# A change to a kernel

A Trainium2 kernel in raw Bass. Each change is traced through the code before it is run; then its result is given, and at the end why.

## The inputs

The reference program's inputs, by name, type and shape:

~~~text
x: float32 [384, 1024]
src: int32 [6528]
dst: int32 [6528]
edge_type_5: int32 [6528]
L0_gnn_edge_type_weights: float32 [4]
L0_gnn_wq: float32 [1024, 1024]
L0_gnn_bq: float32 [1024]
L0_gnn_wk: float32 [1024, 1024]
L0_gnn_bk: float32 [1024]
L0_gnn_wv: float32 [1024, 1024]
L0_gnn_bv: float32 [1024]
L0_gnn_wiq: float32 [1024, 1024]
L0_gnn_biq: float32 [1024]
L0_gnn_wik: float32 [1024, 1024]
L0_gnn_bik: float32 [1024]
L0_gnn_wiv: float32 [1024, 1024]
L0_gnn_biv: float32 [1024]
L0_gnn_wo: float32 [1024, 1024]
L0_gnn_bo: float32 [1024]
L0_ffn_clip_x: float32 [1]
L0_ffn_clip_down: float32 [1]
L0_ffn_w_gate: float32 [352, 1024]
L0_ffn_w_up: float32 [352, 1024]
L0_ffn_w_down: float32 [1024, 352]
~~~

## The kernel

This version passes the check below. Parts that the changes do not touch are left out, as marked.

~~~python
from contextlib import ExitStack
import concourse.bass as bass
from concourse import mybir
F32 = mybir.dt.float32
F32R = mybir.dt.float32r
BF16 = mybir.dt.bfloat16
F16 = mybir.dt.float16
I32 = mybir.dt.int32
I8 = mybir.dt.int8
ALU = mybir.AluOpType
ACT = mybir.ActivationFunctionType
X_AXIS = mybir.AxisListType.X
AXES = (X_AXIS, mybir.AxisListType.XY)
P = 128
N = 384
NT = N // P
C = 1024
KT = C // P
D = 64
HC = C // 2
# ... lines 21 to 25 left out
I_F = 352
I_TILES = [(0, P), (P, P), (2 * P, I_F - 2 * P)]
IT = len(I_TILES)
RING = 4
STAGE = 4
PIECES = [slice(q * C // 4, (q + 1) * C // 4) for q in range(4)]
# ... lines 32 to 46 left out
def gnn_ffn(nc, x, weights, biases, bias_o, edge_cols, edge_rows, edge_w, clips,
            w_gate_up, w_down, codes, out):
    with ExitStack() as ctx:
        def sb(name, shape, dt):
            return ctx.enter_context(nc.sbuf_tensor(name, shape, dt))
        def sem(name):
            return ctx.enter_context(nc.semaphore(name))
        X = sb("X", [P, NT, C], F32)
# ... lines 55 to 64 left out
        ROWS = [slice(h * D, h * D + D) for h in range(2)]
        VA = [sb(f"VA{h}", [P, NT, P], F32R) for h in range(2)]
        guT = sb("guT", [P, KT, 2 * I_F], BF16)
        wdN = sb("wdN", [P, KT, I_F], BF16)
# ... lines 69 to 73 left out
        bounds = sb("bounds", [P, 4], F32)
# ... lines 75 to 92 left out
        mv = sb("mv", [P, NT, 2], F32)
        rs = sb("rs", [P, 7, NT], F32)
        sums = sb("sums", [P, 3], F32)
        smx = sb("smx", [P, 4, 2 * NT], F32)
        wsc = sb("wsc", [P, 2, 4], F32)
        kinds = sb("kinds", [P, 4], F32)
        dsc = sb("dsc", [P, KT], F32)
        gmx = sb("gmx", [P, 13], F32)
        nmean = sb("nmean", [P, NT], F32)
        PS = ctx.enter_context(nc.psum_tensor("PS", [P, 8, HC], F32))
# ... lines 103 to 106 left out
            return 2 + h * NT + m if p < 7 else 2 + (h * NT + m) % 4
        INNER_V = ((7, 6, 5), (0, 1, 4))
        KEYS = 4
        gu_in = [V2[:, 0:2, HC:C], scratch[:, 0:C].rearrange("p (b c) -> p b c", b=2), V2[:, 0:2, 0:HC]]
        dn_in = [V2[:, 2, HC:HC + I_F], scratch[:, C:C + I_F], V2[:, 2, 0:I_F]]
        gu_half = [a.bitcast(F16).rearrange("p b (c two) -> p b c two", two=2)[:, :, :, 0] for a in gu_in]
        dn_half = [a.bitcast(F16).rearrange("p (c two) -> p c two", two=2)[:, :, 0] for a in dn_in]
        FFN_BUF = (2, 0, 1, 2, 0, 1, 0, 1)
        FFN_LANDED = (32, 32, 32, 48, 64, 64, 96, 80)
        SM = [scratch[:, h * NT * N:(h + 1) * NT * N].rearrange("p (t n) -> p t n", t=NT) for h in range(2)]
        mask = scratch[:, 2 * NT * N:3 * NT * N].rearrange("p (t n) -> p t n", t=NT)
        bo_bc = scratch[:, C + I_F:2 * C + I_F]
        at = KT * N // 2
        xqT = scratch[:, 0:at].bitcast(BF16).rearrange("p (k n) -> p k n", k=KT)
        hq = scratch[:, at:at + IT * N // 2].bitcast(BF16).rearrange("p (i n) -> p i n", i=IT)
        at += IT * N // 2
        units = [area.rearrange("p (k n) -> p k n", k=4)
                 for area in [V2[:, u // 2, u % 2 * HC:(u % 2 + 1) * HC] for u in range(4)]
                 + [stage[:, 1, u * HC:(u + 1) * HC] for u in range(2)]]
        unit_q = [unit[:, 0, :].bitcast(I8).rearrange("p (k n) -> p k n", k=4) for unit in units]
        sig, hid = V2[:, :, 0:N], V2[:, :, HC:HC + N]
        hid_q = [V2[:, i, C - P:C - P + N // 4].bitcast(I8) for i in range(IT)]
        down_t = [stage[:, 0:2, :].rearrange("p s c -> p (s c)")[:, n * N:(n + 1) * N] for n in range(4)]
        row_scale = scratch[:, 3 * C - HC:3 * C]
        row_part = [V2[:, m, 0:HC] for m in range(NT)]
        blank = scratch[:, 3 * C:3 * C + N].rearrange("p (a n) -> p a n", a=1)
        tables = [scratch[:, 0:NT * N], scratch[:, NT * N:2 * NT * N],
                  PT[0][0][:, :, :].rearrange("p t n -> p (t n)").bitcast(F32)]
        mask_flat = scratch[:, 2 * NT * N:3 * NT * N]
        gu_ps = PS[:, 2, :].bitcast(F16).rearrange("p (k i) -> p k i", k=KT)
        DN_BANK = (6, 2, 0)
        wdT = stage[:, 2:4, :].rearrange("p s c -> p (s c)").bitcast(BF16)[:, 0:IT * C].rearrange("p (i c) -> p i c", i=IT)
        def dn_ps(i):
# ... lines 140 to 145 stand in the diff
        def x_turned(k):
            return PS[:, k, 0:N].rearrange("p (m n) -> p m n", m=NT) if k < 7 else PS[:, 4:4 + NT, N:HC]
        xt_tile = [[XT[i][:, k, :].rearrange("p (m n) -> p m n", m=NT) for k in range(KT)] for i in range(2)]
        def wo_chunk(c):
            if c < RING:
                return [ring[i][:, c, :] for i in range(2)]
            area, at_c = (QT, (c - RING) * C) if c < 7 else (AT, 0)
            return [area[i][:, :, :].rearrange("p k n -> p (k n)")[:, at_c:at_c + C] for i in range(2)]
        def turned(hf, m):
            return PS[:, TURNED[hf][m], :].rearrange("p (k n) -> p k n", k=4)
        stage_in = [sem(f"stage_in{i}") for i in range(STAGE)]
        w_high = sem("w_high")
        w_low = sem("w_low")
        w_used = sem("w_used")
        x_in = [sem(f"x_in{i}") for i in range(NT)]
        edges_in = sem("edges_in")
        small_in = sem("small_in")
        bc_in = sem("bc_in")
        bo_added = sem("bo_added")
        consts = sem("consts")
        dve_chain = sem("dve_chain")
        act_chain = sem("act_chain")
        sums_in = sem("sums_in")
        var_ready = sem("var_ready")
        root_ready = sem("root_ready")
        y_ready = sem("y_ready")
        t_full = sem("t_full")
        t_high = sem("t_high")
        t_low = sem("t_low")
        proj_high = sem("proj_high")
        proj_low = sem("proj_low")
        acc_free = sem("acc_free")
        rows_ready = sem("rows_ready")
        cols_ready = sem("cols_ready")
        blank_ready = sem("blank_ready")
        kind_ready = sem("kind_ready")
        codes_blank = [sem(f"codes_blank{b}") for b in range(LISTS)]
        place_ready = sem("place_ready")
        scattered = [sem(f"scattered{b}") for b in range(LISTS)]
        code_back = [sem(f"code_back{b}") for b in range(LISTS)]
        pool_chain = sem("pool_chain")
        key_full = sem("key_full")
        key_used = sem("key_used")
        ffn_in = [sem(f"ffn_in{i}") for i in range(3)]
        iv_full = sem("iv_full")
        ffn_q = sem("ffn_q")
        ffn_full = sem("ffn_full")
        ffn_evac = sem("ffn_evac")
        down_packed = sem("down_packed")
        down_full = sem("down_full")
        down_ready = sem("down_ready")
        up_seen = sem("up_seen")
        s_full = [sem(f"s_full{h}") for h in range(2)]
        s_seen = sem("s_seen")
        s_free = sem("s_free")
        greatest_in = sem("greatest_in")
        exp_done = sem("exp_done")
        p_ready = sem("p_ready")
        vp_high = sem("vp_high")
        vp_seen = sem("vp_seen")
        vp_low = sem("vp_low")
        o_full = sem("o_full")
        o_high = sem("o_high")
        o_low = sem("o_low")
        soft_in = sem("soft_in")
        red_t = sem("red_t")
# ... lines 212 to 217 stand in the diff
        t_ready = sem("t_ready")
        y_scaled = sem("y_scaled")
        xq_ready = sem("xq_ready")
        yt_full = sem("yt_full")
        x_added = sem("x_added")
        scales_ready = sem("scales_ready")
        gu_full = sem("gu_full")
        sig_ready = sem("sig_ready")
        h_scale = sem("h_scale")
        ht_ready = sem("ht_ready")
        hq_ready = sem("hq_ready")
        d_full = sem("d_full")
        dsc_ready = sem("dsc_ready")
        d_scaled = sem("d_scaled")
        scale_turned = sem("scale_turned")
        scale_ready = sem("scale_ready")
        row_full = sem("row_full")
        row_scaled = sem("row_scaled")
        row_out = sem("row_out")
        back_full = sem("back_full")
        y_out = sem("y_out")
        out_done = sem("out_done")
        class Chain:
            def __init__(self, eng, s):
                self.eng, self.sem, self.n = eng, s, 0
            def link(self, ins):
                ins.then_inc(self.sem, 1)
                self.n = self.n + 1
            def join(self):
                self.eng.wait_ge(self.sem, self.n)
            def step(self, ins):
                self.link(ins)
# ... lines 250 to 252 left out
        def _(sp):
# ... lines 254 to 256 left out
            def load_ffn(s, taken):
# ... lines 258 to 261 left out
                if j < IT:
                    sp.dma_start(gu_in[buf], w_gate_up[IT * i + j:IT * i + j + 1, :, :].rearrange(
# ... lines 264 to 266 left out
            for t in range(NT):
                sp.dma_start(X[:, t, :], x[t * P:(t + 1) * P, :]).then_inc(x_in[t], 16)
# ... lines 269 to 304 left out
            for m in range(NT):
                sp.wait_ge(row_out, m + 1)
                sp.dma_start(out[m * P:(m + 1) * P, 0:HC], X[:, m, 0:HC]).then_inc(out_done, 16)
            sp.wait_ge(out_done, 16 * (NT + 2))
        @block.gpsimd
        def _(pool):
# ... lines 311 to 324 left out
            pool.memset(gmx[:, 4:4 + IT], 0.0)
# ... lines 326 to 341 left out
            chain.link(pool.tensor_copy(ecol[:, SRC, :], edges[:, 0, :]))
            chain.link(pool.tensor_copy(ecol[:, DST, :], edges[:, 1, :]))
            chain.step(pool.tensor_scalar(ecol[:, TYP, :], edges[:, 2, :], 4.0, -1.0, ALU.min, ALU.add))
            chain.link(pool.tensor_scalar(ecol[:, KEY, :], ecol[:, SRC, :], float(N), None, ALU.mult))
            chain.step(pool.tensor_scalar(ecol[:, NEG, :], ecol[:, TYP, :], 0.0, 4.0, ALU.is_lt, ALU.mult))
            chain.link(pool.tensor_tensor(ecol[:, KEY, :], ecol[:, KEY, :], ecol[:, DST, :], ALU.add))
            chain.step(pool.tensor_tensor(ecol[:, TYP, :], ecol[:, TYP, :], ecol[:, NEG, :], ALU.add))
            pool.sem_inc(cols_ready, 1)
            def edge_values():
                parts = (VAL, NEG, SPARE, SPARE + 1)
                pool.wait_ge(kind_ready, 1)
                for w, to in enumerate(parts):
                    chain.link(pool.tensor_scalar(ecol[:, to, :], ecol[:, TYP, :], float(w), ew[:, 5, w:w + 1],
                                                  ALU.is_equal, ALU.mult))
                chain.join()
                chain.link(pool.tensor_tensor(ecol[:, VAL, :], ecol[:, VAL, :], ecol[:, NEG, :], ALU.add))
                chain.step(pool.tensor_tensor(ecol[:, SPARE, :], ecol[:, SPARE, :], ecol[:, SPARE + 1, :], ALU.add))
                chain.step(pool.tensor_tensor(ecol[:, VAL, :], ecol[:, VAL, :], ecol[:, SPARE, :], ALU.add))
            def low(c, slot):
                pool.wait_ge(w_high, c + 1)
                for piece in PIECES:
                    ins = pool.tensor_tensor(ring[1][:, slot, piece], stage[:, slot % STAGE, piece],
                                             ring[0][:, slot, piece].bitcast(F32), ALU.subtract)
# ... lines 365 to 383 left out
            pool.wait_ge(ffn_full, 6)
            pool.wait_ge(down_packed, 8)
            for b in range(LISTS):
                pool.wait_ge(scattered[b], 16 * PER_LIST)
                pool.dma_start(tables[b].rearrange("p (m n) -> p m n", m=NT),
                               codes[b].rearrange("(m p n) -> p m n", m=NT, p=P)).then_inc(code_back[b], 16)
            pool.wait_ge(w_low, BACK)
            for c in range(BACK, CPAIR + 4):
                low(c, c % RING)
            def spare_low(c):
                pool.wait_ge(w_high, c + 1)
                high, low_part = wo_chunk(c - CO)
                pool.tensor_tensor(low_part, stage[:, c % STAGE, :], high.bitcast(F32), ALU.subtract).then_inc(w_low, 1)
            def pair_v(u):
                for h, r in enumerate(ROWS):
                    if u:
                        pool.wait_ge(o_full, 2 * u + h - 1)
                    pool.tensor_copy(VA[h][:, :, r], V2[:, :, u * P + h * D:u * P + h * D + D]).then_inc(vp_high, 1)
                    pool.wait_ge(vp_high, 2 * u + h + 1)
                    pool.sem_inc(vp_seen, 1)
                    pool.tensor_tensor(VA[h][:, :, ROWS[1 - h]], V2[:, :, u * P + h * D:u * P + h * D + D],
                                       VA[h][:, :, r].bitcast(F32), ALU.subtract).then_inc(vp_low, 1)
            pair_v(0)
            for c in range(CPAIR + 4, 40):
                low(c, c % RING)
            for u in range(5):
                pair_v(u + 1)
                for c in (40 + 2 * u, 41 + 2 * u):
                    low(c, c % RING)
            pair_v(6)
            low(50, 2)
            low(51, 3)
            spare_low(52)
# ... lines 417 to 422 stand in the diff
        @block.scalar
        def _(act):
            chain = Chain(act, act_chain)
            act.dma_start(edges[:, :, :], edge_cols).then_inc(edges_in, 16)
            act.dma_start(erow[:, :], edge_rows).then_inc(edges_in, 16)
            act.dma_start(bias[:, :], biases).then_inc(small_in, 16)
            act.dma_start(ew[:, 0, :], edge_w.rearrange("(a n) -> a n", a=1).to_broadcast([P, 4])
                          ).then_inc(small_in, 16)
            act.dma_start(clip[:, 0, :], clips.rearrange("(a n) -> a n", a=1).to_broadcast([P, 2])
                          ).then_inc(small_in, 16)
            act.wait_ge(consts, 11)
            chain.step(act.activation(rs[:, 6, :], kinds[:, 0:NT], ACT.Sqrt))
            def high(c2, c, slot):
                act.wait_ge(stage_in[slot % STAGE], 16 * (c2 + 1))
                act.wait_ge(w_used, c + 1)
                act.activation(ring[0][:, slot, :], stage[:, slot % STAGE, :], ACT.Copy).then_inc(w_high, 1)
            def spare_high(c):
                act.wait_ge(stage_in[c % STAGE], 16 * (c // STAGE + 1))
                act.wait_ge(w_used, RING + (CO if c == CHUNKS - 1 else CO - 1))
                act.activation(wo_chunk(c - CO)[0], stage[:, c % STAGE, :], ACT.Copy).then_inc(w_high, 1)
            def t_take(tau, bank, dst):
                act.wait_ge(t_full, tau + 1)
                act.activation(dst, PS[:, bank, 0:N], ACT.Copy).then_inc(t_high, 1)
            def root(var, m):
                act.activation(rs[:, 1, m:m + 1], var, ACT.Sqrt, scale=0.25, bias=eps[:, 0:1]).then_inc(root_ready, 1)
            act.wait_ge(var_ready, 1)
            root(mv[:, 0, 1:2], 0)
            act.wait_ge(x_in[1], 16)
            chain.step(act.activation(V2[:, 1, :], X[:, 1, :], ACT.Identity, accum_out=sums[:, 0:1]))
            chain.step(act.activation(sums[:, 1:2], sums[:, 0:1], ACT.Copy, scale=-1.0 / (ROOT_C * C)))
            act.activation(V2[:, 1, :], X[:, 1, :], ACT.Square, scale=1.0 / ROOT_C, bias=sums[:, 1:2],
                           accum_out=sums[:, 2:3]).then_inc(sums_in, 1)
            act.wait_ge(sums_in, 1)
            root(sums[:, 2:3], 1)
            act.wait_ge(var_ready, 2)
            root(mv[:, 2, 1:2], 2)
# ... lines 459 to 461 left out
            for n, k in enumerate(FIRST):
# ... lines 463 to 475 left out
            def ffn_take(s):
# ... lines 477 to 479 left out
                if j < IT:
                    i0, iw = I_TILES[j]
                    act.wait_ge(ffn_full, IT * i + j + 1)
                    act.activation(guT[:, :, I_F * i + i0:I_F * i + i0 + iw], gu_ps[:, :, 0:iw], ACT.Identity,
# ... lines 484 to 522 left out
            def exps(p, h):
                act.wait_ge(greatest_in, 2 * p + h + 1)
                for m in range(NT):
                    ins = act.activation(SM[h][:, m, :], SM[h][:, m, :], ACT.Exp, scale=-1.0,
                                         bias=smx[:, 0, h * NT + m:h * NT + m + 1],
                                         accum_out=smx[:, 2, h * NT + m:h * NT + m + 1])
                ins.then_inc(exp_done, 1)
            def o_take(u, h):
                r = slice(h * D, h * D + D)
# ... lines 532 to 588 left out
            for m in range(NT):
# ... lines 590 to 592 left out
                act.wait_ge(var_ready, 2 + m + 1)
                root(mv[:, m, 1:2], m)
                if m < NT - 1:
                    act.wait_ge(mean_ready, m + 1)
                    act.activation(V2[:, m, :], X[:, m, :], ACT.Identity, bias=nmean[:, m:m + 1]).then_inc(centred, 1)
# ... lines 598 to 602 left out
            for part in range(2):
                ks = slice(2 * part, 2 * part + 2)
                act.wait_ge(yt_full, 1)
                act.activation(unit_q[0][:, ks, :], turned(0, 0)[:, ks, :], ACT.Copy, scale=gmx[:, 11:12]
                               ).then_inc(t_ready, 1)
            for u in range(1, 2 * NT):
                hf, m = u // NT, u % NT
                act.wait_ge(yt_full, 2 * m + hf + 1)
                act.activation(unit_q[u], turned(hf, m), ACT.Copy, scale=gmx[:, 11:12]).then_inc(t_ready, 1)
            act.wait_ge(scales_ready, 1)
            for i, (_, iw) in enumerate(I_TILES):
                act.wait_ge(gu_full, 2 * i + 1)
                act.activation(sig[0:iw, i, :], PS[0:iw, GATE[i], 0:N], ACT.Silu,
                               scale=wsc[0:iw, 0, i:i + 1]).then_inc(sig_ready, 1)
            def down_take(i):
                iw = I_TILES[i][1]
                act.wait_ge(down_full, i + 1)
                act.activation(wdT[0:iw, i, :], dn_ps(i)[0:iw, :], ACT.Copy).then_inc(down_ready, 1)
# ... lines 621 to 623 left out
            for i, (_, iw) in enumerate(I_TILES[1:], 1):
                act.activation(hid_q[i][0:iw, :], hid[0:iw, i, :], ACT.Copy,
                               scale=gmx[0:iw, 12:13]).then_inc(ht_ready, 1)
            down_take(2)
            act.wait_ge(dsc_ready, 1)
            for n, j in enumerate(TURNED_BACK):
                act.wait_ge(d_full, n + 1)
                act.activation(down_t[n], PS[:, DOWN[0][n], 0:N], ACT.Copy, scale=dsc[:, j:j + 1]).then_inc(d_scaled, 1)
            for q in range(2):
                cs = slice(HC + 2 * q * P, HC + 2 * (q + 1) * P)
                act.wait_ge(y_out, 2 * q + 2)
                act.dma_start(out.rearrange("(m p) c -> p m c", p=P)[:, :, cs], X[:, :, cs]).then_inc(out_done, 16)
        @block.tensor
        def _(pe):
            pe.sem_inc(w_used, RING)
            pe.wait_ge(consts, 11)
            def keep_clock(n, columns=slice(0, N), bank=0):
# ... lines 641 to 643 left out
            spare_columns = slice(N, HC)
# ... lines 645 to 655 left out
            def passes(outs, lhs, rhs, start, stop):
                for n, (a, b) in enumerate(((0, 0), (0, 1), (1, 0))):
# ... lines 658 to 675 left out
            def ffn_turn(s):
                if s % 4 == IT:
                    return
                n = IT * (s // 4) + s % 4
# ... lines 680 to 682 left out
                buf, iw = FFN_BUF[s], I_TILES[s % 4][1]
                for k in range(KT):
                    ins = pe.transpose(gu_ps[:, k, 0:iw], gu_half[buf][0:iw, k // 4, k % 4 * P:(k % 4 + 1) * P],
                                       turner[0:iw, 0:iw])
# ... lines 687 to 696 left out
            def low_last(s):
# ... lines 698 to 709 left out
                for n, k in enumerate(FIRST):
# ... lines 711 to 765 left out
            def score(p, tiles):
                for m in tiles:
                    for n, (a, b) in enumerate(((0, 0), (0, 1), (1, 0))):
                        for h, r in enumerate(ROWS):
# ... lines 770 to 867 left out
            def output_last(g):
                if g:
                    pe.wait_ge(x_added, 4)
                cs = slice(g * HC // 2, (g + 1) * HC // 2)
                for j in range(4):
                    w = [chunk[:, :].rearrange("p (k o) -> p k o", k=2) for chunk in wo_chunk(4 + j)]
                    for k2 in range(2):
                        k = 2 * j + k2
                        ins = passes(PS[:, WO[2][1][g], cs], [XT[i][:, k, 2 * P:3 * P] for i in range(2)],
                                     [w[i][:, k2, cs] for i in range(2)], k == 0, k == KT - 1)
                ins.then_inc(wo_full, 1)
            def turn_y(m, hf):
                pe.wait_ge(y_scaled, m + 1 if m < NT - 1 else NT + hf)
                for k in range(4):
                    kc = 4 * hf + k
                    ins = pe.transpose(turned(hf, m)[:, k, :], V2[:, m, kc * P:(kc + 1) * P], ident[:, :])
                ins.then_inc(yt_full, 1)
            def spread_max(n, at_col, turns):
                pe.wait_ge(red_t, turns)
                pe.transpose(PS[:, RED[n], 0:P], gmx[:, at_col:at_col + 1].to_broadcast([P, P]), ident[:, :]
                             ).then_inc(red_b, 1)
            red_columns = slice(P, HC)
            turn_y(0, 0)
            turn_y(0, 1)
            output_last(0)
            output_last(1)
            pe.wait_ge(x_added, 2 * NT)
            for j in range(4):
                ins = pe.transpose(PS[:, SPREAD, j * P:(j + 1) * P], fsc[:, 1, j, 1:2].to_broadcast([P, P]), ident[:, :])
            ins.then_inc(scale_turned, 1)
            turn_y(1, 0)
            turn_y(1, 1)
            pe.wait_ge(x_added, 2 * NT)
            keep_clock(12, red_columns, RED[0])
            spread_max(0, 2, NT)
            turn_y(2, 0)
            pe.wait_ge(scale_ready, 1)
            keep_clock(2, red_columns, WO[2][1][0])
            turn_y(2, 1)
            def gate_up(g, i, ks, ms=slice(0, N)):
                i0, iw = I_TILES[i]
                for k in ks:
                    ins = pe.matmul(PS[0:iw, (GATE, UP)[g][i], ms], guT[:, k, g * I_F + i0:g * I_F + i0 + iw],
                                    xqT[:, k, ms], start=(k == 0 and ms.start == 0), stop=(k == KT - 1 and ms.stop == N),
                                    skip_group_check=True)
                return ins
            tile_columns = [slice(m * P, (m + 1) * P) for m in range(NT)]
            low_half, high_half = range(4), range(4, KT)
            for part in range(2):
                pe.wait_ge(xq_ready, part + 1)
                for i in range(IT):
                    if i == 2:
                        pe.wait_ge(t_ready, 2)
                    gate_up(0, i, low_half[2 * part:2 * part + 2], tile_columns[0])
            for i in range(2):
                pe.wait_ge(t_ready, i + 3)
                gate_up(1, i, low_half, tile_columns[0])
            pe.wait_ge(xq_ready, 3)
            for i in range(IT):
                gate_up(0, i, low_half, tile_columns[1])
            pe.wait_ge(t_ready, 5)
            gate_up(1, 2, low_half, tile_columns[0])
# ... lines 930 to 946 stand in the diff
                if i == 2:
                    pe.wait_ge(up_seen, 1)
                for s in range(KT):
                    ins = pe.transpose(dn_ps(i)[0:iw, s * P:(s + 1) * P], wdN[:, s, i0:i0 + iw], wide[:, 2 * P:3 * P])
                ins.then_inc(down_full, 1)
            spread_max(1, 8, NT + 1)
            pe.wait_ge(sig_ready, 2)
            keep_clock(9, red_columns, GATE[1])
            def down_in(i):
                pe.wait_ge(down_ready, max(i + 1, 2))
                pe.wait_ge(hq_ready, i + 1)
            def direct(m, i):
                iw = I_TILES[i][1]
                ins = pe.matmul(PS[:, DIRECT[m], :], hq[0:iw, i, m * P:(m + 1) * P], wdT[0:iw, i, 0:HC],
                                start=(i == 0), stop=(i == IT - 1), skip_group_check=True)
                if i == IT - 1:
                    ins.then_inc(row_full, 1)
            def down(n):
                j = TURNED_BACK[n]
                for i, (_, iw) in enumerate(I_TILES):
                    ins = pe.matmul(PS[:, DOWN[0][n], 0:N], wdT[0:iw, i, j * P:(j + 1) * P], hq[0:iw, i, :],
                                    start=(i == 0), stop=(i == IT - 1), skip_group_check=True)
                ins.then_inc(d_full, 1)
            def turn_back(n):
                pe.wait_ge(d_scaled, n + 1)
                if n:
                    pe.wait_ge(row_scaled, n)
                for m in range(NT):
                    ins = pe.transpose(PS[:, DOWN[1][n], m * P:(m + 1) * P], down_t[n][:, m * P:(m + 1) * P], ident[:, :])
                ins.then_inc(back_full, 1)
            for i in range(IT):
                down_in(i)
                for m in range(NT):
# ... lines 980 to 988 left out
        def _(dve):
# ... lines 990 to 992 left out
            def root_first(var, m):
                chain.link(dve.tensor_scalar(rs[:, 0, m:m + 1], var, LN_EPS, 0.25, ALU.add, ALU.mult))
            def root_turn(n, m):
                dve.wait_ge(root_ready, n)
                chain.link(dve.reciprocal(rs[:, 4, m:m + 1], rs[:, 1, m:m + 1]))
            def root_next(m):
                chain.link(dve.scalar_tensor_tensor(rs[:, 3, m:m + 1], rs[:, 4, m:m + 1], rs[:, 0, m:m + 1],
                                                    rs[:, 1, m:m + 1], ALU.mult, ALU.add))
            def root_last(m):
                chain.link(dve.reciprocal(rs[:, 2, m:m + 1], rs[:, 3, m:m + 1]))
            def norm(m, cs=slice(0, C)):
                dve.tensor_scalar(V2[:, m, cs], X[:, m, cs], mv[:, m, 0:1], rs[:, 2, m:m + 1],
                                  ALU.subtract, ALU.mult).then_inc(y_ready, 1)
            dve.wait_ge(x_in[0], 16)
            for g in range(2):
                chain.link(dve.bn_stats(stats[:, 0, g, :], X[:, 0, g * HC:(g + 1) * HC]))
            chain.join()
            dve.bn_aggr(mv[:, 0, :], stats[:, 0, :, :].rearrange("p a b -> p (a b)")).then_inc(var_ready, 1)
            dve.wait_ge(var_ready, 1)
            root_first(mv[:, 0, 1:2], 0)
            root_turn(1, 0)
            chain.join()
            root_next(0)
# ... lines 1016 to 1020 left out
            for g in range(2):
                chain.link(dve.bn_stats(stats[:, 2, g, :], X[:, 2, g * HC:(g + 1) * HC]))
            dve.wait_ge(sums_in, 1)
            root_first(sums[:, 2:3], 1)
            chain.link(dve.tensor_scalar(mv[:, 1, 0:1], sums[:, 1:2], -ROOT_C, None, ALU.mult))
            chain.join()
            dve.bn_aggr(mv[:, 2, :], stats[:, 2, :, :].rearrange("p a b -> p (a b)")).then_inc(var_ready, 1)
            root_turn(2, 1)
            chain.join()
            root_next(1)
            dve.wait_ge(var_ready, 2)
            root_first(mv[:, 2, 1:2], 2)
# ... lines 1033 to 1036 left out
            root_next(2)
# ... lines 1038 to 1041 left out
            norm(2, slice(HC, C))
            norm(2, slice(0, HC))
            def t_rest(tau, bank, high, low):
                dve.wait_ge(t_high, tau + 1)
                dve.tensor_tensor(low, PS[:, bank, 0:N], high.bitcast(F32), ALU.subtract).then_inc(t_low, 1)
            for n, k in enumerate(FIRST):
                dve.wait_ge(t_high, n + 1)
                dve.tensor_tensor(xt_tile[1][k], x_turned(k), xt_tile[0][k].bitcast(F32), ALU.subtract).then_inc(t_low, 1)
            SRC, DST, KEY, TYP, NEG, VAL = range(6)
            def tile_low(a, k, b, dst, col):
                dve.wait_ge(proj_high, a + 1)
                at_k = [dst[s][:, bass.ds(k, 1), :].rearrange("p k n -> p (k n)") for s in range(2)]
                dve.scalar_tensor_tensor(at_k[1], PS[:, PROJ + b, 0:N], bias[:, bass.ds(col, 1)],
                                         at_k[0].bitcast(F32), ALU.add, ALU.subtract).then_inc(proj_low, 1)
            dve.wait_ge(small_in, 3 * 16)
            def once(g):
# ... lines 1058 to 1060 left out
                for n in range(4):
                    e = 4 * g + n
                    ins = dve.scalar_tensor_tensor(later[:, g % 2 * 4 + n, :], PS[:, KEYS + g % 2, n * P:(n + 1) * P],
                                                   ecol[:, KEY, e:e + 1], tri[:, :], ALU.is_equal, ALU.mult,
                                                   accum_out=dup[:, e:e + 1])
                ins.then_inc(key_used, 1)
            def ffn_step(s):
                buf, j = FFN_BUF[s], s % 4
                dve.wait_ge(ffn_in[buf], FFN_LANDED[s])
                if j < IT:
                    chain.link(dve.tensor_reduce(fsc[:, 0, s, 0:1], gu_in[buf], AXES[1], ALU.max,
                                                 apply_absolute_value=True))
                chain.step(dve.tensor_reduce(fsc[:, 0, s, 1:2], dn_in[buf], AXES[0], ALU.max,
                                             apply_absolute_value=True))
                both = slice(0 if j < IT else 1, 2)
                chain.step(dve.tensor_scalar(fsc[:, 1, s, both], fsc[:, 0, s, both], 1.0 / QMAX, None, ALU.mult))
                chain.step(dve.reciprocal(fsc[:, 2, s, both], fsc[:, 1, s, both]))
                if j < IT:
                    dve.tensor_scalar(gu_in[buf], gu_in[buf], fsc[:, 2, s, 0:1], MAGIC + HALF_BITS, ALU.mult, ALU.add)
                dve.tensor_scalar(dn_in[buf], dn_in[buf], fsc[:, 2, s, 1:2], MAGIC + HALF_BITS, ALU.mult, ALU.add
# ... lines 1081 to 1083 left out
            def low(c):
                dve.wait_ge(w_high, c + 1)
                dve.tensor_tensor(ring[1][:, c % RING, :], stage[:, c % STAGE, :], ring[0][:, c % RING, :].bitcast(F32),
                                  ALU.subtract).then_inc(w_low, 1)
            def kind_weights():
                dve.wait_ge(soft_in, 1)
                chain.step(dve.scalar_tensor_tensor(ew[:, 4, :], ew[:, 0, :], 0.0, ew[:, 3, :], ALU.max, ALU.add))
                dve.tensor_scalar(ew[:, 5, :], ew[:, 4, :], 1.0 / SCALE, LEAST_WEIGHT, ALU.mult, ALU.max
                                  ).then_inc(kind_ready, 1)
            for s in range(8):
# ... lines 1094 to 1097 left out
                if s == 6:
                    dve.wait_ge(key_used, GROUPS)
                    used = slice(0, LISTS * PER_LIST)
                    dve.scalar_tensor_tensor(place[:, used], dup[:, used], 2.0 ** 20, ecol[:, KEY, used], ALU.mult, ALU.add
# ... lines 1102 to 1113 left out
            for s in range(8):
                low(CQ + 2 + s)
                if s < 2 * NT:
                    m, cs = s // 2, slice(s % 2 * HC, (s % 2 + 1) * HC)
                    dve.tensor_tensor(X[:, m, cs], X[:, m, cs], bo_bc[:, cs], ALU.add).then_inc(bo_added, 1)
# ... lines 1119 to 1121 left out
            chain.step(dve.tensor_scalar(unclip[:, :], clip[:, 2, 0:1], QMAX, None, ALU.mult))
            chain.step(dve.reciprocal(clip[:, 3, :], clip[:, 2, :]))
            chain.step(dve.tensor_scalar(clip[:, 2, :], clip[:, 3, :], 1.0 / QMAX, None, ALU.mult))
# ... lines 1125 to 1128 left out
            def edge_base():
# ... lines 1130 to 1132 left out
                chain.link(dve.tensor_scalar(diag[:, :], ident[:, :], 0.0, NO_EDGE, ALU.is_equal, ALU.mult))
                chain.step(dve.memset(mask_flat, NO_EDGE))
                for m in range(NT):
                    chain.link(dve.scalar_tensor_tensor(mask[:, m, m * P:(m + 1) * P], ident[:, :], ew[:, 5, 3:4],
                                                        diag[:, :], ALU.mult, ALU.add))
# ... lines 1138 to 1151 left out
            def q_low(t):
                dve.wait_ge(proj_high, 2 * t + 25)
                dve.scalar_tensor_tensor(Q2[t % 2][1][:, :], PS[:, PROJ, 0:N], bias[:, BIAS_IQ + t:BIAS_IQ + t + 1],
                                         Q2[t % 2][0][:, :].bitcast(F32), ALU.add, ALU.subtract).then_inc(proj_low, 1)
            def k_low(t):
                dve.wait_ge(proj_high, 2 * t + 26)
                dve.scalar_tensor_tensor(K2[1][:, :], PS[:, PROJ + (t < 2), 0:N], bias[:, BIAS_IK + t:BIAS_IK + t + 1],
                                         K2[0][:, :].bitcast(F32), ALU.add, ALU.subtract).then_inc(proj_low, 1)
            def masked(p, h, tiles):
                for m in tiles:
                    dve.wait_ge(s_full[h], NT * p + m + 1)
                    dve.sem_inc(s_seen, 1)
                    ins = dve.tensor_tensor_reduce(SM[h][:, m, :], PS[:, score_bank(p, h, m), 0:N], mask[:, m, :],
                                                   -SCALE, 3e38, ALU.add, ALU.min,
                                                   smx[:, 0, h * NT + m:h * NT + m + 1])
# ... lines 1167 to 1170 left out
            def normalise(p, h):
                hs = slice(h * NT, (h + 1) * NT)
                dve.wait_ge(exp_done, 2 * p + h + 1)
                chain.step(dve.reciprocal(smx[:, 3, hs], smx[:, 2, hs]))
                for m in range(NT):
                    ins = dve.tensor_scalar(SM[h][:, m, :], SM[h][:, m, :], smx[:, 3, h * NT + m:h * NT + m + 1],
                                            None, ALU.mult)
                ins.then_inc(p_ready, 1)
            def o_rest(u, h):
                r = ROWS[h]
                dve.wait_ge(o_high, 2 * u + h + 1)
                chain.step(dve.scalar_tensor_tensor(XT[1][r, u, :], PS[r, OUT, 0:N], bias[r, BIAS_IV + u:BIAS_IV + u + 1],
                                                    XT[0][r, u, :].bitcast(F32), ALU.add, ALU.subtract))
# ... lines 1184 to 1215 left out
            masked(7, 1, (1, 2))
            normalise(7, 0)
            normalise(7, 1)
            o_rest(6, 1)
            probs_low(7, 0)
            probs_low(7, 1)
            o_rest(7, 0)
            o_rest(7, 1)
            def greatest(n):
                dve.wait_ge(red_b, n + 1)
                chain.step(dve.tensor_reduce(gmx[:, 9 + n:10 + n], PS[:, RED[n], 0:P], X_AXIS, ALU.max))
                return dve.reciprocal(gmx[:, 11 + n:12 + n], gmx[:, 9 + n:10 + n])
            most, least, over, under = (smx[:, c, :] for c in range(4))
            for m in range(NT):
                mean = mv[:, m, 0:1]
                parts = [(0, slice(0, HC), PS[:, WO[m][0], :])]
                if m < NT - 1:
                    parts.append((1, slice(HC, C), PS[:, WO[m][1], :]))
                else:
                    for g in range(2):
                        cs = slice(g * HC // 2, (g + 1) * HC // 2)
                        parts.append((1 + g, slice(HC + cs.start, HC + cs.stop), PS[:, WO[m][1][g], cs]))
                for n, cs, acc in parts:
                    t = 2 * m + n
                    to = most[:, t:t + 1] if t < 2 * NT else bounds[:, 0:1]
                    low_to = least[:, t:t + 1] if t < 2 * NT else bounds[:, 1:2]
                    dve.wait_ge(wo_full, t + 1)
                    dve.sem_inc(s_seen, 1)
                    dve.tensor_tensor_reduce(X[:, m, cs], acc, X[:, m, cs], 1.0, -3e38,
                                             ALU.add, ALU.max, to).then_inc(x_added, 1)
                    dve.wait_ge(x_added, t + 1)
                    chain.link(dve.bn_stats(last_stats[:, n, :] if m == NT - 1 else stats[:, m, n, :], X[:, m, cs]))
# ... lines 1248 to 1254 stand in the diff
                        chain.link(dve.tensor_tensor(least[:, t:t + 1], least[:, t - 1:t], low_to, ALU.min))
                chain.join()
                if m < NT - 1:
                    dve.bn_aggr(mv[:, m, :], stats[:, m, :, :].rearrange("p a b -> p (a b)")).then_inc(var_ready, 1)
                dve.wait_ge(var_ready, 2 + m + 1)
                if m < NT - 1:
# ... lines 1261 to 1277 stand in the diff
                inv = rs[:, 2, m:m + 1]
                if m:
                    dve.wait_ge(red_t, m)
                    dve.scalar_tensor_tensor(gmx[:, m:m + 1], over[:, m:m + 1], inv, gmx[:, m - 1:m],
                                             ALU.mult, ALU.max).then_inc(red_t, 1)
                else:
                    dve.tensor_tensor(gmx[:, m:m + 1], over[:, m:m + 1], inv, ALU.mult).then_inc(red_t, 1)
                dve.tensor_scalar(scaled_inv[:, m:m + 1], inv, unclip[:, 0:1], None, ALU.mult).then_inc(inv_ready, 1)
            def last_y(hf):
                cs = slice(hf * HC, (hf + 1) * HC)
                dve.tensor_scalar(V2[:, NT - 1, cs], X[:, NT - 1, cs], mv[:, NT - 1, 0:1], scaled_inv[:, NT - 1:NT],
                                  ALU.subtract, ALU.mult).then_inc(y_scaled, 1)
            dve.wait_ge(inv_ready, NT)
            dve.wait_ge(y_scaled, NT - 1)
            last_y(0)
            greatest(0).then_inc(x_scaled, 1)
            last_y(1)
            def widen(src, dst):
                return dve.tensor_copy(dst, src)
            for part in range(2):
                ks = slice(2 * part, 2 * part + 2)
                dve.wait_ge(t_ready, part + 1)
                widen(unit_q[0][:, ks, :], xqT[:, ks, 0:P]).then_inc(xq_ready, 1)
            for u in range(1, 2 * NT):
                hf, m = u // NT, u % NT
                dve.wait_ge(t_ready, u + 2)
                widen(unit_q[u], xqT[:, 4 * hf:4 * hf + 4, m * P:(m + 1) * P]).then_inc(xq_ready, 1)
                if u == NT:
                    dve.wait_ge(x_scaled, 1)
                    dve.tensor_scalar(wsc[:, :, :], fsc[:, 1, :, 0].rearrange("p (g i) -> p g i", g=2), gmx[:, 9:10],
                                      clip[:, 2, 0:1], ALU.mult, ALU.mult).then_inc(scales_ready, 1)
# ... lines 1309 to 1322 stand in the diff
            greatest(1).then_inc(h_scale, 1)
            dve.tensor_scalar(dsc[:, :], fsc[:, 1, :, 1], gmx[:, 10:11], None, ALU.mult).then_inc(dsc_ready, 1)
            dve.wait_ge(h_scale, 1)
            chain.step(dve.tensor_scalar(hid_q[0], hid[:, 0, :], gmx[:, 12:13], None, ALU.mult))
            widen(hid_q[0], hq[:, 0, :]).then_inc(hq_ready, 1)
            for i, (_, iw) in enumerate(I_TILES[1:], 1):
                dve.wait_ge(ht_ready, i)
                widen(hid_q[i][0:iw, :], hq[0:iw, i, :]).then_inc(hq_ready, 1)
            dve.wait_ge(scale_ready, 1)
            for m in range(NT):
                dve.wait_ge(row_full, m + 1)
                dve.scalar_tensor_tensor(row_part[m], PS[:, DIRECT[m], :], gmx[:, 10:11], row_scale, ALU.mult, ALU.mult
                                         ).then_inc(row_scaled, 1)
            for n, j in enumerate(TURNED_BACK):
                cs = slice(j * P, (j + 1) * P)
                dve.wait_ge(back_full, n + 1)
                dve.tensor_tensor(X[:, :, cs], PS[:, DOWN[1][n], 0:N].rearrange("p (m n) -> p m n", m=NT), X[:, :, cs],
                                  ALU.add).then_inc(y_out, 1)
NAMES = ["x", "weights", "biases", "bias_o", "edge_cols", "edge_rows", "edge_w", "clips",
         "w_gate_up", "w_down"]
def layout(x, src, dst, edge_type_5, L0_gnn_edge_type_weights, L0_gnn_wq, L0_gnn_bq, L0_gnn_wk, L0_gnn_bk,
           L0_gnn_wv, L0_gnn_bv, L0_gnn_wiq, L0_gnn_biq, L0_gnn_wik, L0_gnn_bik, L0_gnn_wiv, L0_gnn_biv,
           L0_gnn_wo, L0_gnn_bo, L0_ffn_clip_x, L0_ffn_clip_down, L0_ffn_w_gate, L0_ffn_w_up, L0_ffn_w_down):
    import numpy as np
    def tiles(w):
        return np.asarray(w).reshape(KT, P, KT, P).transpose(0, 3, 2, 1).reshape(KT, P, C)
    def halves(w):
        return np.asarray(w).reshape(2, HC, 4, 2, P).transpose(0, 2, 4, 3, 1).reshape(8, P, C)
    pairs = np.stack([tiles(L0_gnn_wiq), tiles(L0_gnn_wik)], axis=1).reshape(16, P, C)
    weights = np.concatenate([tiles(L0_gnn_wv), halves(L0_gnn_wiv), tiles(L0_gnn_wq), tiles(L0_gnn_wk), pairs,
                              halves(L0_gnn_wo)])
    biases = np.concatenate([np.asarray(b).reshape(KT, P) for b in
                             (L0_gnn_bv, L0_gnn_bq, L0_gnn_bk, L0_gnn_biq, L0_gnn_bik, L0_gnn_biv)]).T
    ones = np.ones((IT * P - I_F, C), np.float32)
    edge = [np.concatenate([np.asarray(a, np.int32), np.full(EC * P - E, f, np.int32)]).reshape(EC, P)
            for a, f in ((src, -1), (dst, -1), (edge_type_5, 1))]
    return {
# ... lines 1360 to 1365 left out
        "w_gate_up": np.concatenate([np.asarray(L0_ffn_w_gate), ones, np.asarray(L0_ffn_w_up), ones]
                                    ).reshape(2 * IT, P, C),
        "w_down": np.asarray(L0_ffn_w_down).reshape(KT, P, I_F),
# ... lines 1369 to 1382 left out
~~~

## The check

Each version is built for the chip and then run in the instruction-level simulator with its race detector on. The run must end, and the outputs must be finite and agree with the reference within bounds. A version can fail by a data race, a semaphore race, a deadlock, NaN or inf, wrong values, a read of memory that it has not written, or a refusal by the build. The simulator fills memory that was never written with NaN and refuses most reads of bytes that still belong to an earlier tile.

## Change 1, to the kernel above

~~~diff
--- before.py
+++ after.py
@@ -140,6 +140,7 @@
             return PS[:, DN_BANK[i], :].bitcast(BF16)
         WO, GATE, UP, DOWN, RED = ((0, 6), (7, 4), (5, (2, 4))), (2, 5, 1), (0, 7, 3), ((6, 2, 3, 4), (0, 5, 1, 7)), (5, 4)
         DIRECT, SPREAD = (5, 1, 7), 2
+        UP_PIECES = ((slice(0, N),), (slice(0, N),), (slice(0, 2 * P), slice(2 * P, N)))
         TURNED = ((1, 0, 7), (3, 6, 4))
         V_BANK = (7, 6, 0, 1, 0, 1, 0, 1)
         FIRST = (4, 5, 6, 0, 1, 2, 3, 7)
@@ -212,6 +213,8 @@
         red_b = sem("red_b")
         wo_full = sem("wo_full")
         mean_ready = sem("mean_ready")
+        lowest_in = sem("lowest_in")
+        reach_in = sem("reach_in")
         inv_ready = sem("inv_ready")
         centred = sem("centred")
         x_scaled = sem("x_scaled")
@@ -417,6 +420,14 @@
             pair_v(7)
             for c in range(53, CHUNKS):
                 spare_low(c)
+            most, least, over, under = (smx[:, c, :] for c in range(4))
+            m, t = NT - 1, 2 * NT - 1
+            pool.wait_ge(var_ready, 2 + NT)
+            pool.tensor_scalar(over[:, m:m + 1], bounds[:, 0:1], most[:, t:t + 1], mv[:, m, 0:1],
+                               ALU.max, ALU.subtract).then_inc(reach_in, 1)
+            pool.wait_ge(lowest_in, 1)
+            pool.tensor_scalar(under[:, m:m + 1], bounds[:, 1:2], least[:, t:t + 1], mv[:, m, 0:1],
+                               ALU.min, ALU.subtract).then_inc(reach_in, 1)
             for m in range(NT):
                 pool.wait_ge(row_scaled, m + 1)
                 pool.tensor_tensor(X[:, m, 0:HC], row_part[m], X[:, m, 0:HC], ALU.add).then_inc(row_out, 1)
@@ -930,17 +941,18 @@
             for i in range(IT):
                 gate_up(1, i, low_half, tile_columns[1])
             pe.wait_ge(xq_ready, 4)
-            for g in range(2):
-                for i in range(IT):
-                    gate_up(g, i, low_half, tile_columns[2])
-            for m in range(NT):
-                pe.wait_ge(xq_ready, m + 5)
-                ins = gate_up(0, 0, high_half, tile_columns[m])
-            ins.then_inc(gu_full, 1)
             for i in range(IT):
                 for g in range(2):
-                    if (g, i) != (0, 0):
-                        gate_up(g, i, high_half).then_inc(gu_full, 1)
+                    gate_up(g, i, low_half, tile_columns[2])
+                if i == 0:
+                    for m in range(NT):
+                        pe.wait_ge(xq_ready, m + 5)
+                        ins = gate_up(0, 0, high_half, tile_columns[m])
+                    ins.then_inc(gu_full, 1)
+                else:
+                    gate_up(0, i, high_half).then_inc(gu_full, 1)
+                for ms in UP_PIECES[i]:
+                    gate_up(1, i, high_half, ms).then_inc(gu_full, 1)
             for i, (i0, iw) in enumerate(I_TILES):
                 if i == 1:
                     pe.wait_ge(sig_ready, 1)
@@ -1248,7 +1260,11 @@
                     if t == 2 * NT:
                         chain.join()
                         dve.bn_aggr(mv[:, m, :], last_stats[:, :, :].rearrange("p a b -> p (a b)")).then_inc(var_ready, 1)
-                    chain.link(dve.tensor_reduce(low_to, X[:, m, cs], X_AXIS, ALU.min))
+                    lowest = dve.tensor_reduce(low_to, X[:, m, cs], X_AXIS, ALU.min)
+                    if t == 2 * NT:
+                        lowest.then_inc(lowest_in, 1)
+                    else:
+                        chain.link(lowest)
                     if t == 2 * NT - 1:
                         chain.join()
                         chain.link(dve.tensor_tensor(most[:, t:t + 1], most[:, t - 1:t], to, ALU.max))
@@ -1261,17 +1277,20 @@
                     dve.tensor_scalar(nmean[:, m:m + 1], mean, -1.0, None, ALU.mult).then_inc(mean_ready, 1)
                 root_first(mv[:, m, 1:2], m)
                 t = 2 * m
-                high_two, low_two = ((most[:, t:t + 1], least[:, t:t + 1]) if m < NT - 1 else
-                                     (bounds[:, 0:1], bounds[:, 1:2]))
-                chain.link(dve.tensor_scalar(over[:, m:m + 1], high_two, most[:, t + 1:t + 2], mean,
-                                             ALU.max, ALU.subtract))
-                chain.link(dve.tensor_scalar(under[:, m:m + 1], low_two, least[:, t + 1:t + 2], mean,
-                                             ALU.min, ALU.subtract))
+                if m < NT - 1:
+                    chain.link(dve.tensor_scalar(over[:, m:m + 1], most[:, t:t + 1], most[:, t + 1:t + 2], mean,
+                                                 ALU.max, ALU.subtract))
+                    chain.link(dve.tensor_scalar(under[:, m:m + 1], least[:, t:t + 1], least[:, t + 1:t + 2], mean,
+                                                 ALU.min, ALU.subtract))
                 root_turn(NT + m + 1, m)
                 chain.join()
+                if m == NT - 1:
+                    root_next(m)
+                    dve.wait_ge(reach_in, 2)
                 chain.link(dve.scalar_tensor_tensor(over[:, m:m + 1], under[:, m:m + 1], -1.0, over[:, m:m + 1],
                                                     ALU.mult, ALU.max))
-                root_next(m)
+                if m < NT - 1:
+                    root_next(m)
                 chain.join()
                 root_last(m)
                 chain.join()
@@ -1309,14 +1328,15 @@
             for i, (_, iw) in enumerate(I_TILES):
                 sg, ht = sig[0:iw, i, :], hid[0:iw, i, :]
                 dve.wait_ge(sig_ready, i + 1)
-                dve.wait_ge(gu_full, 2 * i + 2)
-                dve.scalar_tensor_tensor(ht, PS[0:iw, UP[i], 0:N], wsc[0:iw, 1, i:i + 1], sg,
-                                         ALU.mult, ALU.mult).then_inc(up_seen, 1)
-                dve.wait_ge(up_seen, i + 1)
-                chain.link(dve.tensor_reduce(gmx[0:iw, 4 + i:5 + i], ht, X_AXIS, ALU.max, apply_absolute_value=True))
-                if i == 1:
+                for n, ms in enumerate(UP_PIECES[i]):
+                    dve.wait_ge(gu_full, 2 * i + 2 + n)
+                    dve.scalar_tensor_tensor(ht[:, ms], PS[0:iw, UP[i], ms], wsc[0:iw, 1, i:i + 1], sg[:, ms],
+                                             ALU.mult, ALU.mult).then_inc(up_seen, 1)
+                if i == 2:
                     chain.join()
                     chain.link(dve.tensor_scalar(gmx[:, 7:8], gmx[:, 4:5], gmx[:, 5:6], clip[:, 2, 1:2], ALU.max, ALU.mult))
+                dve.wait_ge(up_seen, i + len(UP_PIECES[i]))
+                chain.link(dve.tensor_reduce(gmx[0:iw, 4 + i:5 + i], ht, X_AXIS, ALU.max, apply_absolute_value=True))
             chain.join()
             dve.scalar_tensor_tensor(gmx[:, 8:9], gmx[:, 6:7], clip[:, 2, 1:2], gmx[:, 7:8], ALU.mult, ALU.max
                                      ).then_inc(red_t, 1)
~~~

### Trace

1. The diff, in order.
   - New constant `UP_PIECES`: tiles 0 and 1 in one piece, tile 2 in columns 0:256 and 256:384.
   - New semaphores `lowest_in` and `reach_in`.
   - Pool: two `tensor_scalar` into `over[:, 2:3]` and `under[:, 2:3]`, after `var_ready` 5 and `lowest_in` 1.
   - PE: gate/up reordered per tile i. Up matmuls are issued per piece, each piece incrementing `gu_full`.
   - DVE: the minimum at t = 6 increments `lowest_in` instead of the chain.
   - DVE: for m = 2 the over/under pair is gone, `root_next` moves up, and `reach_in` 2 is awaited.
   - DVE: the hidden product runs per piece. The `gmx[:, 7:8]` step moves to i = 2, before the last reduce.

2. Pool inputs. Is everything it reads finished at `pool.wait_ge(var_ready, 2 + NT)`, which is 5? `var_ready` gets 2 from the first norm, then 3 (m = 0), 4 (m = 1) and 5 from the `bn_aggr` at t = 6. Before that `bn_aggr` DVE runs `chain.join()`, which covers the links made at t = 5: `most[:, 5:6]` and `least[:, 5:6]`. `bounds[:, 0:1]` is the accumulator of the reduce at t = 6, which DVE awaited with `dve.wait_ge(x_added, t + 1)`. `mv[:, 2, 0:1]` is the output of the `bn_aggr` itself. `bounds[:, 1:2]` comes from `lowest`, which carries `lowest_in`. All inputs are ordered.

3. Pool outputs. `over` and `under` are rows 2 and 3 of `smx`, column 2. Old users are the exp accumulators (awaited through `exp_done` by DVE) and the DVE `normalise`, all earlier than the joined DVE work behind `var_ready` 5. DVE reads both only after `dve.wait_ge(reach_in, 2)`; two increments exist, and a wait for the full total needs both. The operands are all SBUF, so the rule that GpSimd has no PSUM port is kept. The max/min and subtract arithmetic equals the removed DVE lines.

4. Can Pool be too late and block DVE for ever? Pool stands behind `spare_low(53..)`, which the output matmuls need before `wo_full` anyway. Its new waits depend only on DVE instructions issued before DVE's `reach_in` wait. Its later `row_scaled` waits come after. No cycle.

5. Root chain for m = 2. `root_turn` links a reciprocal, `chain.join()` follows, then `root_next(2)` reads `rs` rows 4, 0 and 1, all finished. The over step links, the next `chain.join()` covers it and `root_next`, and then `root_last` runs. The removed chain link at t = 6 is replaced by `reach_in`, since Pool passed `lowest_in`. Ordered.

6. PE order and accumulation. The start condition is `k == 0 and ms.start == 0`, so only the first column tile of each low half starts. Banks are GATE 2, 5, 1 and UP 0, 7, 3, six distinct banks. Tile column 2 of each bank is written without start on cleared bits, then the high half adds. The pieces of up 2 never start (k from 4), so no bits are cleared midway. Every column of every bank still gets eight k contributions.

7. `xq_ready` counts: parts give 1 and 2, units 1 to 5 give 3 to 7. At i = 0 the waits 5, 6 and 7 cover all high tiles before any other high matmul. Nothing at i = 1 or 2 needs more.

8. `gu_full` values: gate 0 = 1, up 0 = 2, gate 1 = 3, up 1 = 4, gate 2 = 5, up 2 piece 0 = 6, piece 1 = 7. ACT waits 1, 3, 5. DVE waits 2, 4, then 6 and 7. The counts match. The Trainium skill's TensorE page says matmuls complete in program order, so each value identifies its writers.

9. `up_seen`: increments 1, 2, 3, 4. The DVE waits before the reduce are 1, 2 and 4, from `i + len(UP_PIECES[i])`. PE's `pe.wait_ge(up_seen, 1)` guards `DN_BANK[2]` = 0, which is UP[0]. Correct. `gmx[:, 7:8]` at i = 2 follows a join covering the reduces of columns 4 and 5, and the closing join covers both it and column 6.

10. Bank use during the split. Does DVE read a bank that PE may still write? For i = 2, n = 0, DVE waits `sig_ready` 3 and `gu_full` 6, then reads `PS[0:96, 3, 0:256]`. After increment 6, PE issues `gate_up(1, 2, high_half, slice(256, 384))`: four matmuls writing `PS[0:96, 3, 256:384]`, same bank 3, same partitions 0 to 95. PE has no wait between piece 0 and piece 1. DVE waits for 7 only before its second piece, after the first read is issued.

11. Could another wait close it? `sig_ready` 3 comes from the ACT Silu of bank 1, which waits `gu_full` 5, reached before either up piece. Thus it orders nothing about piece 1. DVE's earlier work on tiles 0 and 1 depends on `gu_full` at most 4. No path leads from the piece 1 matmuls to the first DVE read, or from that read to those matmuls.

12. Do disjoint columns make it harmless? The Trainium skill's PSUM page says that a TensorE write and a VectorE read in the same bank and 32-partition quadrant collide even at disjoint columns, and that guards must go by bank. Quadrants 0, 1 and 2 are all shared here. In contrast, the printed `output_last` split puts its two column halves in separate banks, `WO[2][1]` = (2, 4), so its reader never meets the second half's writes.

13. Timing: Silu on 384 columns costs roughly 0.5 to 0.6 µs after increment 5, and the two up pieces together take about 0.64 µs of warm matmul time. Overlap is plausible but tight; whichever way it falls, nothing orders the pair.

14. Other bank neighbours. ACT reads bank 2 while PE writes 0, 5, 7; DVE reads bank 0 while PE writes 5 or 7; DVE reads bank 7 while PE writes 1 or 3. All are different banks. The later `dn_ps` banks 6, 2 and 0 are guarded by bank for 2 and 0.

15. Weighing. The Pool handoff, the counts and the accumulation flags close. The unclosed place is bank 3: the DVE product on columns 0:256 against PE's unordered writes to columns 256:384. Values would still be right if nothing collided, since the bytes are disjoint, so the expected first failure is the race detector reporting a PSUM bank conflict. The remaining doubt is whether the detector works by bank or by bytes.

Verdict before the run: it fails with a data race (chance of passing: 21 in 100).

### Result

The version failed with a data race.

~~~text
PsumBankConflict: PSUM bank conflict (core 0): DVE READ(PS) and the earlier PE WRITE(PS) both use PSUM bank 3, partitions 0-31, and nothing orders them: the earlier instruction is PE instruction #2009 and engine DVE is only synchronized with PE instructions through #2005.
Prior Instruction I-3618 :  PE Matmult out=[dt.float32@PS_set+1792:[[4096, 96], [1, 128]]] in=[dt.bfloat16@scratch_set+2944:[[6912, 128], [1, 128]], dt.bfloat16@guT_set+5536:[[5632, 128], [1, 96]]] start_tensor_calc=False stop_tensor_calc=True tile_size=(128, 128) tile_position=(0, 0)  update:S[gu_full]++1
Current Instruction I-4617 : DVE TensorScalarPtr wait:S[gu_full]>=6 out=[dt.float32@V2_set+2560:[[3072, 96], [1, 256]]] in=[dt.float32@PS_set+1536:[[4096, 96], [1, 256]], dt.float32@wsc_set+6:[[8, 96], [1, 1]], dt.float32@V2_set+2048:[[3072, 96], [1, 256]]] op0=AluOpType.mult reverse0=False op1=AluOpType.mult reverse1=False apply_transpose=False is_tensor_scalar_addr=False is_scalar_tensor_tensor=True is_tensor_tensor_scan=False negate_second_output=False  update:S[up_seen]++1
~~~

## Trying a fix

Steps 10 to 12 of the trace found this fault. PE #2009, ending up tile 2's piece 1, writes bank 3 and increments `gu_full` to 7. DVE's product waits only for 6, so is ordered through #2005. Moving columns 256:384 to bank 4, idle there, keeps the split.

~~~diff
--- before.py
+++ after.py
@@ -142,4 +142,6 @@
         DIRECT, SPREAD = (5, 1, 7), 2
         UP_PIECES = ((slice(0, N),), (slice(0, N),), (slice(0, 2 * P), slice(2 * P, N)))
+        def up_bank(i, ms):
+            return RED[1] if i == IT - 1 and ms.start == 2 * P else UP[i]
         TURNED = ((1, 0, 7), (3, 6, 4))
         V_BANK = (7, 6, 0, 1, 0, 1, 0, 1)
@@ -918,7 +920,10 @@
             def gate_up(g, i, ks, ms=slice(0, N)):
                 i0, iw = I_TILES[i]
+                pieces = UP_PIECES[i] if g else (slice(0, N),)
+                first = ms.start in [piece.start for piece in pieces]
+                last = ms.stop in [piece.stop for piece in pieces]
                 for k in ks:
-                    ins = pe.matmul(PS[0:iw, (GATE, UP)[g][i], ms], guT[:, k, g * I_F + i0:g * I_F + i0 + iw],
-                                    xqT[:, k, ms], start=(k == 0 and ms.start == 0), stop=(k == KT - 1 and ms.stop == N),
+                    ins = pe.matmul(PS[0:iw, up_bank(i, ms) if g else GATE[i], ms], guT[:, k, g * I_F + i0:g * I_F + i0 + iw],
+                                    xqT[:, k, ms], start=(k == 0 and first), stop=(k == KT - 1 and last),
                                     skip_group_check=True)
                 return ins
@@ -1331,5 +1336,5 @@
                 for n, ms in enumerate(UP_PIECES[i]):
                     dve.wait_ge(gu_full, 2 * i + 2 + n)
-                    dve.scalar_tensor_tensor(ht[:, ms], PS[0:iw, UP[i], ms], wsc[0:iw, 1, i:i + 1], sg[:, ms],
+                    dve.scalar_tensor_tensor(ht[:, ms], PS[0:iw, up_bank(i, ms), ms], wsc[0:iw, 1, i:i + 1], sg[:, ms],
                                              ALU.mult, ALU.mult).then_inc(up_seen, 1)
                 if i == 2:
~~~

Piece 0 stays in bank 3 while piece 1 accumulates in bank 4. PE passes `xq_ready` 7 before its first write there, after ACT read `turned(1, 2)`. `spread_max(1, 8, NT + 1)` reuses bank 4 only after `red_t`, so after both products. The new bank gets its own start at k = 0 and all eight k terms; semaphore counts stay the same. The remaining risk is a fault hidden behind this one, such as in the Pool handoff. Chance of passing: 88 in 100.

The patched version passed the check.

The run confirms that columns 256:384 of up tile 2 can accumulate in bank 4 with their own start at k = 0; the patched version was not run on a chip. The patch cures the fault and adds no wait: the first product can still run beside the last four up matmuls. It gives up no part of the change, but occupies a further bank. The added stop for piece 0 was not tested alone.

## Why change 1 failed

The deciding rule comes from the Trainium skill's PSUM page: TensorE and VectorE accesses must be ordered per bank and 32-partition quadrant, even when their columns are disjoint. Before the change the whole up tile carried one increment, and DVE waited for that, so no up matmul of the tile was left when DVE read.

A chip would be harmed whenever the accesses overlap: the page reports `PSUM_COLLISION` and wrong data for such reads (this kernel was not run on one).

The trace in hindsight. The verdict and the expected kind of failure were right. Steps 10, 11 and 12 decided it and hold: the missing order, `sig_ready` ruled out as a substitute, and the rule by bank. Step 4 leans on waits in left-out lines for the `spare_low` order. The result settles step 15's doubt: the detector works by bank, since the reported column ranges are disjoint. The overlap times in step 13 were not tested. The patched version keeps the Pool handoff, and it passed there, in line with steps 2 to 5.

To carry over. When one PSUM result is split into pieces with a semaphore increment each, check which bank each piece uses: a VectorE or ScalarE read released by the first piece conflicts with TensorE's later pieces in the same bank and quadrant where nothing orders the two, though their columns are disjoint.
